# A change to a kernel

A Trainium2 kernel in Tile for eight cores. Each change is traced through the code before it is run; then its result is given, and at the end why.

## The inputs

From the reference program:

~~~python
kernel_name = 'mk_decoder_postln_d1_seqx_r4_56c701'
~~~

The reference program's inputs, by name, type and shape, before any split over the cores:

~~~text
x: bfloat16 [1, 2048, 256]
ctx_1024: bfloat16 [1, 1601, 256]
L0_attn_Wq: bfloat16 [64, 256]
L0_attn_Wk: bfloat16 [64, 256]
L0_attn_Wv: bfloat16 [64, 256]
L0_attn_Wo: bfloat16 [256, 64]
L0_xattn_Wq: bfloat16 [256, 1024]
L0_xattn_Wkv: bfloat16 [256, 2048]
L0_xattn_Wout: bfloat16 [1024, 256]
L0_xattn_bout: bfloat16 [256]
L0_ffn_w1_w: bfloat16 [1024, 256]
L0_ffn_w1_s: bfloat16 [1024]
L0_ffn_w2_w: bfloat16 [1024, 256]
L0_ffn_w2_s: bfloat16 [1024]
L0_ffn_h1_w: bfloat16 [1024, 1024]
L0_ffn_h1_s: bfloat16 [1024]
L0_ffn_h2_w: bfloat16 [1024, 1024]
L0_ffn_h2_s: bfloat16 [1024]
L0_ffn_w3_w: bfloat16 [256, 1024]
L0_ffn_w3_s: bfloat16 [256]
~~~

## The kernel

This version passes the check below.

~~~python
import numpy as np
import concourse.bass as bass
import concourse.tile as tile
from concourse import mybir
from concourse.expressions import smin
BF = mybir.dt.bfloat16
F32 = mybir.dt.float32
AF = mybir.ActivationFunctionType
OP = mybir.AluOpType
ET = mybir.EngineType
NCTX = 1601
D = 256
H = 1024
ROWS = 256
EXW = 72
def input_shard_spec():
    return {"x": (None, ("core_a", "core_b", "hbm"), None)}
def _table():
    t = np.zeros((8, 16), np.float32)
    for r in range(8):
        t[r, 0:8] = np.arange(8) < r
        for j in range(2):
            b = 2 * r + j
            start = min(128 * b, NCTX - 128)
            t[r, 8 + j] = float(128 * b - start)
            t[r, 10 + j] = float(NCTX - 128 * b)
    return t
def kernel(tc, ins, outs):
    nc = tc.nc
    out = outs[0]
    x, ctx = ins["x"], ins["ctx_1024"]
    wq, wk, wv, wo = (ins["L0_attn_W" + c] for c in "qkvo")
    xwkv, xwout, xbout = ins["L0_xattn_Wkv"], ins["L0_xattn_Wout"], ins["L0_xattn_bout"]
    w1, w2, h1, h2, w3 = (ins["L0_ffn_%s_w" % n] for n in ("w1", "w2", "h1", "h2", "w3"))
    s1, s2, sh1, sh2, s3 = (ins["L0_ffn_%s_s" % n] for n in ("w1", "w2", "h1", "h2", "w3"))
    table = nc.inline_tensor(_table(), name="rank_table")
    dep_sync = mybir.DependencyInfo(mybir.DependencyClass.Sync, mybir.DependencyReason.DATA)
    with (
        tc.sbuf_pool(name="sb", bufs=1) as sb,
        tc.psum_pool(name="ps", bufs=1) as pp,
        tc.manual_schedule(engines={ET.PE, ET.Activation, ET.DVE, ET.Pool, ET.SP}),
    ):
        def mm(name, dt=F32, tag="mm", bufs=6):
            n = 512 if dt == F32 else 1024
            return pp.tile([128, n], dt, name=name, tag=tag, bufs=bufs)
        def T(shape, dt, name, **kw):
            return sb.tile(shape, dt, name=name, **kw)
        ex = T([128, 8, EXW], BF, "ex")
        every = [T([128, 8, D], BF, "every%d" % j) for j in range(2)]
        with tc.collective(
            replica_groups=[list(range(8))], shared_outs=[ex[:]], sems=1
        ) as cc:
            xo = T([128, 2, D], BF, "xo")
            nc.sync.dma_start(out=xo[:], in_=x[0].rearrange("(j p) d -> p j d", p=128))
            wkvn = T([128, D], BF, "wkvn")
            wqn = T([64, D], BF, "wqn")
            won = T([128, 2, 64], BF, "won")
            nc.scalar.dma_start(out=wkvn[0:64, :], in_=wk[:, :])
            nc.scalar.dma_start(out=wkvn[64:128, :], in_=wv[:, :])
            nc.scalar.dma_start(out=wqn[:], in_=wq[:, :])
            nc.scalar.dma_start(out=won[:], in_=wo[:, :].rearrange("(j p) k -> p j k", p=128))
            ident = T([128, 128], BF, "ident")
            nc.vector.memset(ident[:], 0.0)
            nc.gpsimd.affine_select(out=ident[:], in_=ident[:], pattern=[[-1, 128]], compare_op=OP.not_equal,
                                    fill=1.0, base=0, channel_multiplier=1)
            cmask = T([128, 384], BF, "cmask")
            nc.vector.memset(cmask[:], 1.0)
            pid_g = nc.gpsimd.partition_id()
            tab = T([128, 16], F32, "tab")
            nc.gpsimd.dma_start(out=tab[:], in_=table[bass.ds(pid_g, 1), :].to_broadcast([128, 16]))
            dif = T([128, 128], F32, "dif")
            nc.gpsimd.iota(dif[:], pattern=[[-1, 128]], base=0, channel_multiplier=1,
                           allow_small_or_imprecise_dtypes=True)
            col = T([128, 128], F32, "col")
            nc.gpsimd.iota(col[:], pattern=[[1, 128]], base=0, channel_multiplier=0,
                           allow_small_or_imprecise_dtypes=True)
            for o in (0, 256):
                nc.gpsimd.affine_select(out=cmask[:, o : o + 128], in_=cmask[:, o : o + 128], pattern=[[1, 128]],
                                        compare_op=OP.is_ge, fill=0.0, base=0, channel_multiplier=-1)
            pid_s = nc.sync.partition_id()
            ctxa = T([128, 2, D], BF, "ctxa")
            for j in range(2):
                st = smin((pid_s * 2 + j) * 128, NCTX - 128)
                nc.sync.dma_start(out=ctxa[:, j, :], in_=ctx[0, bass.ds(st, 128), :])
            xwv = T([128, 2, H], BF, "xwv")
            nc.sync.dma_start(out=xwv[:], in_=xwkv[:, H : 2 * H].rearrange("(c p) i -> p c i", p=128))
            xwo = T([128, 8, D], BF, "xwo")
            nc.sync.dma_start(out=xwo[:], in_=xwout[:, :].rearrange("(b p) d -> p b d", p=128))
            eps = T([128, 1], F32, "eps")
            nc.vector.memset(eps[:], 1e-5)
            oner = T([1, 128], BF, "oner")
            nc.vector.memset(oner[:], 1.0)
            woT = T([65, D + 1], BF, "woT")
            nc.vector.memset(woT[:], 0.0)
            nc.vector.memset(woT[64:65, D : D + 1], 1.0)
            vo = T([128, 2, 65], BF, "vo")
            nc.vector.memset(vo[:, :, 64:65], 1.0)
            pay = T([128, EXW], BF, "pay")
            nc.vector.memset(pay[:], 0.0)
            wkvT = T([128, 2, 128], BF, "wkvT")
            wqT = T([128, 2, 64], BF, "wqT")
            xoT = T([128, 2, ROWS], BF, "xoT")
            px_ = mm("px_", BF)
            for k in range(2):
                for j in range(2):
                    nc.tensor.transpose(px_[:, k * 256 + j * 128 : k * 256 + j * 128 + 128],
                                        xo[:, j, k * 128 : k * 128 + 128], ident[:])
            nc.scalar.copy(xoT[:], px_[:, 0:512].rearrange("p (k s) -> p k s", k=2))
            pt = mm("pt", BF)
            for k in range(2):
                nc.tensor.transpose(pt[:, k * 128 : k * 128 + 128], wkvn[:, k * 128 : k * 128 + 128], ident[:])
            nc.vector.tensor_copy(wkvT[:], pt[:, 0:256].rearrange("p (k c) -> p k c", k=2))
            pt = mm("pt", BF)
            for k in range(2):
                nc.tensor.transpose(pt[:, k * 64 : k * 64 + 64], wqn[:, k * 128 : k * 128 + 128], ident[0:64, 0:64])
            nc.vector.tensor_copy(wqT[:], pt[:, 0:128].rearrange("p (k c) -> p k c", k=2))
            pk, pv = mm("pk"), mm("pv")
            for j in range(2):
                for k in range(2):
                    nc.tensor.matmul(pk[:, j * 64 : j * 64 + 64], xoT[:, k, j * 128 : j * 128 + 128],
                                     wkvT[:, k, 0:64], start=(k == 0), stop=(k == 1))
            for j in range(2):
                for k in range(2):
                    nc.tensor.matmul(pv[:, j * 64 : j * 64 + 64], xoT[:, k, j * 128 : j * 128 + 128],
                                     wkvT[:, k, 64:128], start=(k == 0), stop=(k == 1))
            ke = T([128, 128], F32, "ke")
            kr = T([128, 128], F32, "kr")
            kf = T([128, 2, 64], BF, "kf")
            nc.scalar.activation(ke[:], pk[:, 0:128], AF.Exp)
            nc.scalar.activation(kr[:], pk[:, 0:128], AF.Relu)
            nc.vector.tensor_copy(vo[:, :, 0:64], pv[:, 0:128].rearrange("p (j c) -> p j c", j=2))
            nc.vector.scalar_tensor_tensor(kf[:].rearrange("p j c -> p (j c)"), ke[:], 1.0, kr[:],
                                           op0=OP.min, op1=OP.add)
            pqk = mm("pqk")
            for i, w in enumerate((wqT, wkvT)):
                for k in range(2):
                    nc.tensor.matmul(pqk[0:64, i * 256 : i * 256 + 256], w[:, k, 0:64], xoT[:, k, :],
                                     start=(k == 0), stop=(k == 1))
            pS = mm("pS")
            for j in range(2):
                nc.tensor.matmul(pS[0:64, 0:65], kf[:, j, :], vo[:, j, :], start=(j == 0), stop=(j == 1))
            sel = T([128, 2, 128], BF, "sel")
            mmean = T([128, 2, 128], F32, "mmean")
            rm = T([128, 2], BF, "rm")
            for j in range(2):
                nc.vector.tensor_scalar(rm[:, j : j + 1], dif[:, 0:1], tab[:, 8 + j : 9 + j], None, op0=OP.is_ge)
            psum_c = mm("psum_c")
            for c in range(2):
                for j in range(2):
                    nc.tensor.matmul(psum_c[:, c : c + 1], ctxa[:, j, c * 128 : c * 128 + 128], rm[:, j : j + 1],
                                     start=(j == 0), stop=(j == 1))
            nc.vector.tensor_copy(pay[:, 66:68], psum_c[:, 0:2])
            nc.vector.tensor_copy(pay[0:64, 0:65], pS[0:64, 0:65])
            cc.remote_dma_broadcast_einops(ex[:], pay[:], remote_sem=cc.sems[0], repeat="R p f -> S p R f")
            cc.wait_inc(cc.sems[0], 16, acquire=[ex[:]])
        qe = T([64, 512], F32, "qe")
        qr = T([64, 512], F32, "qr")
        qkT = T([64, 2, ROWS], BF, "qkT")
        nc.scalar.activation(qe[:], pqk[0:64, :], AF.Exp)
        nc.scalar.activation(qr[:], pqk[0:64, :], AF.Relu)
        nc.vector.scalar_tensor_tensor(qkT[:].rearrange("p a s -> p (a s)"), qe[:], 1.0, qr[:],
                                       op0=OP.min, op1=OP.add)
        imask = T([64, 8, 64], BF, "imask")
        for r in range(8):
            nc.vector.tensor_scalar(imask[:, r, :], ident[0:64, 0:64], tab[0:64, r : r + 1], None, op0=OP.mult)
        for j in range(2):
            nc.vector.tensor_scalar(sel[:, j, :], dif[:], tab[:, 8 + j : 9 + j], None, op0=OP.is_equal)
            nc.vector.tensor_scalar(mmean[:, j, :], col[:], tab[:, 10 + j : 11 + j], 1.0 / NCTX,
                                    op0=OP.is_ge, op1=OP.mult)
        pa = mm("pa")
        nc.tensor.matmul(pa[:, 0:256], qkT[:, 1, 0:128], qkT[:, 0, :], start=True, stop=True)
        nc.tensor.matmul(pa[:, 256:384], qkT[:, 1, 128:256], qkT[:, 0, 128:256], start=True, stop=True)
        aT = T([128, 384], BF, "aT")
        nc.vector.tensor_tensor(aT[:], pa[:, 0:384], cmask[:], op=OP.mult)
        pt = mm("pt", BF)
        for k in range(2):
            nc.tensor.transpose(pt[0:64, k * 128 : k * 128 + 128], won[:, k, :], ident[:])
        nc.vector.tensor_copy(woT[0:64, 0:D], pt[0:64, 0:D])
        pc = mm("pc", tag="pc", bufs=1)
        for c in range(2):
            for j in range(2):
                nc.tensor.matmul(pc[:, c * 256 + j * 128 : c * 256 + j * 128 + 128],
                                 ctxa[:, j, c * 128 : c * 128 + 128], sel[:, j, :], start=True, stop=True)
        xwvT = T([128, 8, D], BF, "xwvT")
        for i in range(4):
            pt = mm("pt", BF)
            for b in range(2):
                ib = 2 * i + b
                for c in range(2):
                    nc.tensor.transpose(pt[:, b * 256 + c * 128 : b * 256 + c * 128 + 128],
                                        xwv[:, c, ib * 128 : ib * 128 + 128], ident[:])
            (nc.scalar.copy if i % 2 == 0 else nc.vector.tensor_copy)(
                xwvT[:, 2 * i : 2 * i + 2, :], pt[:, 0:512].rearrange("p (b c) -> p b c", b=2))
        pP = mm("pP")
        for r in range(8):
            first = nc.tensor.matmul(pP[0:64, 0:65], imask[:, r, :], ex[0:64, r, 0:65],
                                     start=(r == 0), stop=(r == 7))
        arrived = first
        S = T([64, 65], BF, "S")
        nc.vector.tensor_copy(S[:], pP[0:64, 0:65])
        meanT = T([128, 2], F32, "meanT")
        nc.vector.tensor_reduce(meanT[:], ex[:, :, 66:68].rearrange("p r c -> p c r"),
                                axis=mybir.AxisListType.X, op=OP.add)
        w1T = T([128, 2, H], BF, "w1T")
        w2T = T([128, 2, H], BF, "w2T")
        h1T = T([128, 8, H], BF, "h1T")
        h2T = T([128, 8, H], BF, "h2T")
        w3T = T([128, 8, D], BF, "w3T")
        trs = []
        for c in range(2):
            sl = slice(c * 512, (c + 1) * 512)
            for w, wT in ((w1, w1T), (w2, w2T)):
                trs.append(nc.sync.dma_start_transpose(out=wT[:, :, sl], in_=w[sl, :]))
        for w, wT in ((h1, h1T), (h2, h2T)):
            for c in range(2):
                sl = slice(c * 512, (c + 1) * 512)
                trs.append(nc.sync.dma_start_transpose(out=wT[:, :, sl], in_=w[sl, :]))
        trs.append(nc.sync.dma_start_transpose(out=w3T[:], in_=w3[:, :]))
        tc.add_manual_dep(trs[0].ins, arrived.ins.name, dep_sync, reason="remote writes have landed")
        bo = T([1, D], BF, "bo")
        nc.gpsimd.dma_start(out=bo[:], in_=xbout[None, :])
        scn = T([32, 128], BF, "scn")
        for i, s in enumerate((s1, s2, sh1, sh2)):
            nc.gpsimd.dma_start(out=scn[8 * i : 8 * i + 8, :], in_=s.rearrange("(b p) -> b p", p=128))
        s3b = T([128, D], BF, "s3b")
        nc.gpsimd.dma_start(out=s3b[:], in_=s3[None, :].to_broadcast([128, D]))
        pn = mm("pn")
        nc.tensor.matmul(pn[0:65, 0:256], vo[:, 0, :], aT[:, 0:256], start=True, stop=False)
        nc.tensor.matmul(pn[0:65, 128:256], vo[:, 1, :], aT[:, 256:384], start=False, stop=False)
        nc.tensor.matmul(pn[0:65, 0:256], S[:], qkT[:, 0, :], start=False, stop=True)
        nT = T([65, 256], BF, "nT")
        nc.vector.tensor_copy(nT[:], pn[0:65, 0:256])
        ctxT = T([128, 2, ROWS], BF, "ctxT")
        pM = mm("pM")
        for ib in range(8):
            nc.tensor.matmul(pM[:, 0:256], xwvT[:, ib, 0:128], xwo[:, ib, :], start=(ib == 0), stop=(ib == 7))
        po = []
        for j in range(2):
            p = mm("po")
            nc.tensor.matmul(p[:, 0 : D + 1], nT[:, j * 128 : j * 128 + 128], woT[:], start=True, stop=True)
            po.append(p)
        pM2 = mm("pM2")
        for ib in range(8):
            nc.tensor.matmul(pM2[:, 0:256], xwvT[:, ib, 128:256], xwo[:, ib, :], start=(ib == 0), stop=(ib == 7))
        M = T([128, 2, D], BF, "M")
        nc.scalar.copy(M[:, 0, :], pM[:, 0:256])
        nc.scalar.copy(M[:, 1, :], pM2[:, 0:256])
        x1 = [T([128, D], F32, "x1_%d" % j) for j in range(2)]
        for j in range(2):
            rd = T([128, 1], F32, "rd%d" % j)
            nc.vector.tensor_scalar(rd[:], po[j][:, D : D + 1], 1e-6, None, op0=OP.add)
            nc.vector.reciprocal(rd[:], rd[:])
            nc.vector.scalar_tensor_tensor(x1[j][:], po[j][:, 0:D], rd[:], xo[:, j, :], op0=OP.mult, op1=OP.add)
        for c in range(2):
            nc.vector.scalar_tensor_tensor(ctxT[:, c, :], mmean[:].rearrange("p j s -> p (j s)"),
                                           meanT[:, c : c + 1], pc[:, c * 256 : c * 256 + 256],
                                           op0=OP.mult, op1=OP.add)
        px = mm("px", tag="px", bufs=1)
        for j in range(2):
            for c in range(2):
                nc.tensor.matmul(px[:, j * 256 : j * 256 + 256], ctxT[:, c, j * 128 : j * 128 + 128], M[:, c, :],
                                 start=(c == 0), stop=False)
            nc.tensor.matmul(px[:, j * 256 : j * 256 + 256], oner[:], bo[:], start=False, stop=True)
        def stats(src, tag):
            st = T([128, 6], F32, tag + "st")
            mv = T([128, 2], F32, tag + "mv")
            rs = T([128, 1], F32, tag + "rs")
            nc.vector.bn_stats(st[:], src)
            nc.vector.bn_aggr(mv[:], st[:])
            nc.scalar.activation(rs[:], mv[:, 1:2], AF.Sqrt, bias=eps[:])
            return mv, rs
        st1 = [stats(x1[j][:], "a%d" % j) for j in range(2)]
        z = [T([128, D], F32, "z%d" % j) for j in range(2)]
        st2 = []
        for j in range(2):
            rs = st1[j][1]
            nc.vector.reciprocal(rs[:], rs[:])
            nc.vector.scalar_tensor_tensor(z[j][:], x1[j][:], rs[:], px[:, j * 256 : j * 256 + 256],
                                           op0=OP.mult, op1=OP.add)
            st2.append(stats(z[j][:], "b%d" % j))
        x2 = T([128, 2, D], BF, "x2")
        x2T = T([128, 2, ROWS], BF, "x2T")
        for j in range(2):
            mv, rs = st2[j]
            nc.vector.reciprocal(rs[:], rs[:])
            nc.vector.tensor_scalar(x2[:, j, :], z[j][:], mv[:, 0:1], rs[:], op0=OP.subtract, op1=OP.mult)
            pt = mm("pt", BF)
            for k in range(2):
                nc.tensor.transpose(pt[:, k * 128 : k * 128 + 128], x2[:, j, k * 128 : k * 128 + 128], ident[:])
            nc.vector.tensor_copy(x2T[:, :, j * 128 : j * 128 + 128],
                                  pt[:, 0:256].rearrange("p (k s) -> p k s", k=2))
            if j == 0:
                pt = mm("pt", BF)
                nc.tensor.transpose(pt[:, 0:32], scn[:], ident[0:32, 0:32])
                sc = T([128, 32], F32, "sc")
                nc.vector.tensor_copy(sc[:], pt[:, 0:32])
        ha = T([128, 8, ROWS], BF, "ha")
        hb = T([128, 8, ROWS], BF, "hb")
        hc = T([128, 8, ROWS], BF, "hc")
        def glu(hf):
            s = slice(hf * 128, hf * 128 + 128)
            for o in range(8):
                pg = mm("pg")
                for i, wT in enumerate((w1T, w2T)):
                    for k in range(2):
                        nc.tensor.matmul(pg[:, i * 128 : i * 128 + 128], wT[:, k, o * 128 : o * 128 + 128],
                                         x2T[:, k, s], start=(k == 0), stop=(k == 1))
                sg = T([128, 128], F32, "sg", tag="sg", bufs=3)
                nc.scalar.activation(sg[:], pg[:, 0:128], AF.Silu, scale=sc[:, o : o + 1])
                nc.vector.scalar_tensor_tensor(ha[:, o, s], pg[:, 128:256], sc[:, 8 + o : 9 + o], sg[:],
                                               op0=OP.mult, op1=OP.mult)
        def hidden(wT, src, dst, so, s):
            n = s.stop - s.start
            for o in range(8):
                ph = mm("ph")
                for k in range(8):
                    nc.tensor.matmul(ph[:, 0:n], wT[:, k, o * 128 : o * 128 + 128], src[:, k, s],
                                     start=(k == 0), stop=(k == 7))
                nc.scalar.activation(dst[:, o, s], ph[:, 0:n], AF.Gelu, scale=sc[:, so + o : so + o + 1])
        def last(cc, j):
            py = mm("py")
            for k in range(8):
                nc.tensor.matmul(py[:, 0:256], hc[:, k, j * 128 : j * 128 + 128], w3T[:, k, :],
                                 start=(k == 0), stop=(k == 7))
            x3 = T([128, D], F32, "x3", tag="x3", bufs=2)
            nc.vector.tensor_tensor(x3[:], py[:, 0:256], x2[:, j, :], op=OP.add)
            mv, rs = stats(x3[:], "c%d" % j)
            nc.vector.reciprocal(rs[:], rs[:])
            y = T([128, D], BF, "y%d" % j)
            nc.vector.tensor_scalar(y[:], x3[:], mv[:, 0:1], rs[:], op0=OP.subtract, op1=OP.mult)
            cc.remote_dma_broadcast_einops(every[j][:], y[:], remote_sem=cc.sems[j],
                                           repeat="R p f -> S p R f")
            cc.wait_inc(cc.sems[j], 16, acquire=[every[j][:]])
            nc.sync.dma_start(out=out[0].rearrange("(r j p) d -> j p r d", r=8, p=128)[j], in_=every[j][:])
        glu(0)
        glu(1)
        hidden(h1T, ha, hb, 16, slice(0, 256))
        nc.vector.tensor_tensor(w3T[:], w3T[:], s3b[:].unsqueeze(1).to_broadcast([128, 8, D]), op=OP.mult)
        with tc.collective(
            replica_groups=[list(range(8))], shared_outs=[every[0][:], every[1][:]], sems=2
        ) as cc:
            hidden(h2T, hb, hc, 24, slice(0, 128))
            last(cc, 0)
            hidden(h2T, hb, hc, 24, slice(128, 256))
            last(cc, 1)
~~~

## The check

Each version is built for the chip and then run in the instruction-level simulator with its race detector on. The run must end, and the outputs must be finite and agree with the reference within bounds. A version can fail by a data race, a semaphore race, a deadlock, NaN or inf, wrong values, a read of memory that it has not written, or a refusal by the build. The simulator fills memory that was never written with NaN and refuses most reads of bytes that still belong to an earlier tile. Tile gives a tile its slot at its first write; tiles of one tag take their slots in the order in which the code first writes them, while other ready work may be reordered; a deadlock over slots is found when the kernel is built.

## Change 1, to the kernel above

~~~diff
--- before.py
+++ after.py
@@ -8,22 +8,20 @@
 AF = mybir.ActivationFunctionType
 OP = mybir.AluOpType
 ET = mybir.EngineType
+AX = ("core_a", "core_b", "hbm")
 NCTX = 1601
 D = 256
 H = 1024
 ROWS = 256
 EXW = 72
 def input_shard_spec():
-    return {"x": (None, ("core_a", "core_b", "hbm"), None)}
+    return {"x": (None, AX, None), "L0_xattn_Wkv": (AX, None)}
 def _table():
     t = np.zeros((8, 16), np.float32)
     for r in range(8):
         t[r, 0:8] = np.arange(8) < r
-        for j in range(2):
-            b = 2 * r + j
-            start = min(128 * b, NCTX - 128)
-            t[r, 8 + j] = float(128 * b - start)
-            t[r, 10 + j] = float(NCTX - 128 * b)
+        t[r, 8] = -float(256 * r - min(256 * r, NCTX - 256))
+        t[r, 9] = float(NCTX - 256 * r)
     return t
 def kernel(tc, ins, outs):
     nc = tc.nc
@@ -34,273 +32,287 @@
     w1, w2, h1, h2, w3 = (ins["L0_ffn_%s_w" % n] for n in ("w1", "w2", "h1", "h2", "w3"))
     s1, s2, sh1, sh2, s3 = (ins["L0_ffn_%s_s" % n] for n in ("w1", "w2", "h1", "h2", "w3"))
     table = nc.inline_tensor(_table(), name="rank_table")
-    dep_sync = mybir.DependencyInfo(mybir.DependencyClass.Sync, mybir.DependencyReason.DATA)
     with (
         tc.sbuf_pool(name="sb", bufs=1) as sb,
         tc.psum_pool(name="ps", bufs=1) as pp,
         tc.manual_schedule(engines={ET.PE, ET.Activation, ET.DVE, ET.Pool, ET.SP}),
     ):
-        def mm(name, dt=F32, tag="mm", bufs=6):
-            n = 512 if dt == F32 else 1024
-            return pp.tile([128, n], dt, name=name, tag=tag, bufs=bufs)
+        def bank(i, name, dt=F32):
+            return pp.tile([128, 512 if dt == F32 else 1024], dt, name=name, tag="b%d" % i, bufs=1)
         def T(shape, dt, name, **kw):
             return sb.tile(shape, dt, name=name, **kw)
+        def transpose(dst, src, n=128):
+            nc.tensor.transpose(dst, src, ident[:, 0:n])
+        xo = T([128, 2, D], BF, "xo")
+        nc.sync.dma_start(out=xo[:], in_=x[0].rearrange("(j p) d -> p j d", p=128))
+        wn = T([128, 3, D], BF, "wn")
+        for i, w in enumerate((wk, wv, wq)):
+            nc.sync.dma_start(out=wn[0:64, i, :], in_=w[:, :])
+        xwv = T([128, H], BF, "xwv")
+        nc.sync.dma_start(out=xwv[0:32, :], in_=xwkv[:, H : 2 * H])
+        xwo = T([128, 8, D], BF, "xwo")
+        nc.sync.dma_start(out=xwo[:], in_=xwout[:, :].rearrange("(b p) d -> p b d", p=128))
+        won = T([128, 2, 128], BF, "won")
+        nc.sync.dma_start(out=won[:, :, 0:64], in_=wo[:, :].rearrange("(j p) k -> p j k", p=128))
+        bo = T([128, D], BF, "bo")
+        nc.sync.dma_start(out=bo[0:1, :], in_=xbout[None, :])
+        scn = T([128, 128], BF, "scn")
+        for i, s in enumerate((s1, s2, sh1, sh2)):
+            nc.sync.dma_start(out=scn[8 * i : 8 * i + 8, :], in_=s.rearrange("(b p) -> b p", p=128))
+        s3b = T([128, D], BF, "s3b")
+        nc.sync.dma_start(out=s3b[:], in_=s3[None, :].to_broadcast([128, D]))
+        dif = T([128, 2, ROWS], F32, "dif")
+        nc.gpsimd.iota(dif[:], pattern=[[-128, 2], [1, ROWS]], base=0, channel_multiplier=-1,
+                       allow_small_or_imprecise_dtypes=True)
+        zt = T([128, 512], BF, "zt")
+        nc.vector.memset(zt[:], 0.0)
+        eps = T([128, 1], F32, "eps")
+        nc.vector.memset(eps[:], 1e-5)
+        junk = T([128, 1], F32, "junk")
+        nc.scalar.activation(junk[:], eps[:], AF.Exp)
+        pid = nc.scalar.partition_id()
+        tab = T([128, 16], F32, "tab")
+        nc.scalar.dma_start(out=tab[:], in_=table[bass.ds(pid, 1), :].to_broadcast([128, 16]))
+        ctxa = T([128, 2, D], BF, "ctxa")
+        nc.scalar.dma_start(out=ctxa[:], in_=ctx[0, bass.ds(smin(pid * 256, NCTX - 256), 256), :].rearrange(
+            "(j p) d -> p j d", p=128))
+        nc.vector.memset(wn[64:128], 0.0)
+        ident = T([128, 128], BF, "ident")
+        nc.vector.tensor_scalar(ident[:], dif[:, 0, 0:128], 0.0, None, op0=OP.is_equal)
+        kf = T([128, 2, 128], BF, "kf")
+        nc.vector.memset(kf[:, :, 64:128], 0.0)
+        vo = T([128, 2, 65], BF, "vo")
+        nc.vector.memset(vo[:, :, 64:65], 1.0)
+        nc.vector.memset(xwv[32:128, :], 0.0)
+        imask = T([128, 8, 128], BF, "imask")
+        nc.vector.memset(imask[:], 0.0)
+        c128 = T([128, 128], BF, "c128")
+        nc.vector.memset(c128[:], 1.0 / 128)
+        ones = T([128, 256], BF, "ones")
+        nc.vector.memset(ones[:], 1.0)
+        nc.vector.memset(won[:, :, 64:128], 0.0)
+        xwvT = T([128, 384], BF, "xwvT")
+        nc.vector.memset(xwvT[:, 256:384], 0.0)
+        woT = T([65, D + 1], BF, "woT")
+        nc.vector.memset(woT[:], 0.0)
+        nc.vector.memset(woT[64:65, D : D + 1], 1.0)
+        cmask = T([128, 384], BF, "cmask")
+        nc.gpsimd.memset(scn[:], 0.0)
+        nc.gpsimd.memset(bo[:], 0.0)
         ex = T([128, 8, EXW], BF, "ex")
+        M = T([128, 2, D], BF, "M")
         every = [T([128, 8, D], BF, "every%d" % j) for j in range(2)]
+        pw = bank(7, "pw")
+        def warm(n, cols=128):
+            for _ in range(n):
+                nc.tensor.matmul(pw[:, 0:cols], zt[:, 0:128], zt[:, 0:cols], start=True, stop=True)
         with tc.collective(
-            replica_groups=[list(range(8))], shared_outs=[ex[:]], sems=1
+            replica_groups=[list(range(8))], shared_outs=[ex[:], M[:]], sems=2
         ) as cc:
-            xo = T([128, 2, D], BF, "xo")
-            nc.sync.dma_start(out=xo[:], in_=x[0].rearrange("(j p) d -> p j d", p=128))
-            wkvn = T([128, D], BF, "wkvn")
-            wqn = T([64, D], BF, "wqn")
-            won = T([128, 2, 64], BF, "won")
-            nc.scalar.dma_start(out=wkvn[0:64, :], in_=wk[:, :])
-            nc.scalar.dma_start(out=wkvn[64:128, :], in_=wv[:, :])
-            nc.scalar.dma_start(out=wqn[:], in_=wq[:, :])
-            nc.scalar.dma_start(out=won[:], in_=wo[:, :].rearrange("(j p) k -> p j k", p=128))
-            ident = T([128, 128], BF, "ident")
-            nc.vector.memset(ident[:], 0.0)
-            nc.gpsimd.affine_select(out=ident[:], in_=ident[:], pattern=[[-1, 128]], compare_op=OP.not_equal,
-                                    fill=1.0, base=0, channel_multiplier=1)
-            cmask = T([128, 384], BF, "cmask")
-            nc.vector.memset(cmask[:], 1.0)
-            pid_g = nc.gpsimd.partition_id()
-            tab = T([128, 16], F32, "tab")
-            nc.gpsimd.dma_start(out=tab[:], in_=table[bass.ds(pid_g, 1), :].to_broadcast([128, 16]))
-            dif = T([128, 128], F32, "dif")
-            nc.gpsimd.iota(dif[:], pattern=[[-1, 128]], base=0, channel_multiplier=1,
-                           allow_small_or_imprecise_dtypes=True)
-            col = T([128, 128], F32, "col")
-            nc.gpsimd.iota(col[:], pattern=[[1, 128]], base=0, channel_multiplier=0,
-                           allow_small_or_imprecise_dtypes=True)
-            for o in (0, 256):
-                nc.gpsimd.affine_select(out=cmask[:, o : o + 128], in_=cmask[:, o : o + 128], pattern=[[1, 128]],
-                                        compare_op=OP.is_ge, fill=0.0, base=0, channel_multiplier=-1)
-            pid_s = nc.sync.partition_id()
-            ctxa = T([128, 2, D], BF, "ctxa")
-            for j in range(2):
-                st = smin((pid_s * 2 + j) * 128, NCTX - 128)
-                nc.sync.dma_start(out=ctxa[:, j, :], in_=ctx[0, bass.ds(st, 128), :])
-            xwv = T([128, 2, H], BF, "xwv")
-            nc.sync.dma_start(out=xwv[:], in_=xwkv[:, H : 2 * H].rearrange("(c p) i -> p c i", p=128))
-            xwo = T([128, 8, D], BF, "xwo")
-            nc.sync.dma_start(out=xwo[:], in_=xwout[:, :].rearrange("(b p) d -> p b d", p=128))
-            eps = T([128, 1], F32, "eps")
-            nc.vector.memset(eps[:], 1e-5)
-            oner = T([1, 128], BF, "oner")
-            nc.vector.memset(oner[:], 1.0)
-            woT = T([65, D + 1], BF, "woT")
-            nc.vector.memset(woT[:], 0.0)
-            nc.vector.memset(woT[64:65, D : D + 1], 1.0)
-            vo = T([128, 2, 65], BF, "vo")
-            nc.vector.memset(vo[:, :, 64:65], 1.0)
+            warm(4, 512)
+            xoT = T([128, 2, ROWS], BF, "xoT")
+            wT = T([128, 3, 2, 64], BF, "wT")
+            px_ = [bank(k, "px_%d" % k, BF) for k in range(2)]
+            for k in range(2):
+                for j in range(2):
+                    transpose(px_[k][:, j * 128 : j * 128 + 128], xo[:, j, k * 128 : k * 128 + 128])
+            pwT = [bank(2 + i, "pwT%d" % i, BF) for i in range(3)]
+            for i in range(2):
+                for k in range(2):
+                    transpose(pwT[i][:, k * 64 : k * 64 + 64], wn[:, i, k * 128 : k * 128 + 128], 64)
+            nc.vector.tensor_copy(xoT[:, 0, :], px_[0][:, 0:256])
+            nc.scalar.copy(wT[:, 0].rearrange("p k c -> p (k c)"), pwT[0][:, 0:128])
+            nc.scalar.copy(xoT[:, 1, :], px_[1][:, 0:256])
+            nc.vector.tensor_copy(wT[:, 1].rearrange("p k c -> p (k c)"), pwT[1][:, 0:128])
+            for k in range(2):
+                transpose(pwT[2][:, k * 64 : k * 64 + 64], wn[:, 2, k * 128 : k * 128 + 128], 64)
+            warm(2)
+            pk, pv = bank(5, "pk"), bank(6, "pv")
+            for j in range(2):
+                o = pk[:, j * 64 : j * 64 + 64]
+                nc.tensor.matmul(o, c128[:], ones[:, 0:64], start=True, stop=False)
+                for k in range(2):
+                    nc.tensor.matmul(o, xoT[:, k, j * 128 : j * 128 + 128], wT[:, 0, k, :],
+                                     start=False, stop=(k == 1))
+            for j in range(2):
+                for k in range(2):
+                    nc.tensor.matmul(pv[:, j * 64 : j * 64 + 64], xoT[:, k, j * 128 : j * 128 + 128],
+                                     wT[:, 1, k, :], start=(k == 0), stop=(k == 1))
+            negone = T([128, 1], F32, "negone")
+            nc.gpsimd.memset(negone[:], -1.0)
+            ke = T([128, 128], F32, "ke")
+            nc.scalar.activation(ke[:], pk[:, 0:128], AF.Exp, bias=negone[:])
+            nc.scalar.copy(wT[:, 2].rearrange("p k c -> p (k c)"), pwT[2][:, 0:128])
+            rm = T([128, 2], BF, "rm")
+            nc.vector.tensor_copy(vo[:, :, 0:64], pv[:, 0:128].rearrange("p (j c) -> p j c", j=2))
+            nc.vector.tensor_scalar(rm[:], dif[:, :, 0], tab[:, 8:9], None, op0=OP.is_le)
+            nc.vector.scalar_tensor_tensor(kf[:, :, 0:64], ke[:].rearrange("p (j c) -> p j c", j=2), 1.0,
+                                           pk[:, 0:128].rearrange("p (j c) -> p j c", j=2),
+                                           op0=OP.min, op1=OP.max)
+            pq = bank(0, "pq")
+            for k in range(2):
+                nc.tensor.matmul(pq[0:64, 0:256], wT[:, 2, k, :], xoT[:, k, :], start=(k == 0), stop=False)
+            nc.tensor.matmul(pq[0:64, 0:256], c128[:, 0:64], ones[:], start=False, stop=True)
+            cperm = ctxa[:].rearrange("p j (R b q) -> p j b R q", b=2, q=16)
+            psum_c = bank(1, "psum_c")
+            for b in range(2):
+                for j in range(2):
+                    nc.tensor.matmul(psum_c[:, b : b + 1], cperm[:, j, b], rm[:, j : j + 1],
+                                     start=(j == 0), stop=(j == 1))
+            pS = bank(2, "pS")
+            for j in range(2):
+                nc.tensor.matmul(pS[:, 0:65], kf[:, j, :], vo[:, j, :], start=(j == 0), stop=(j == 1))
             pay = T([128, EXW], BF, "pay")
             nc.vector.memset(pay[:], 0.0)
-            wkvT = T([128, 2, 128], BF, "wkvT")
-            wqT = T([128, 2, 64], BF, "wqT")
-            xoT = T([128, 2, ROWS], BF, "xoT")
-            px_ = mm("px_", BF)
-            for k in range(2):
-                for j in range(2):
-                    nc.tensor.transpose(px_[:, k * 256 + j * 128 : k * 256 + j * 128 + 128],
-                                        xo[:, j, k * 128 : k * 128 + 128], ident[:])
-            nc.scalar.copy(xoT[:], px_[:, 0:512].rearrange("p (k s) -> p k s", k=2))
-            pt = mm("pt", BF)
-            for k in range(2):
-                nc.tensor.transpose(pt[:, k * 128 : k * 128 + 128], wkvn[:, k * 128 : k * 128 + 128], ident[:])
-            nc.vector.tensor_copy(wkvT[:], pt[:, 0:256].rearrange("p (k c) -> p k c", k=2))
-            pt = mm("pt", BF)
-            for k in range(2):
-                nc.tensor.transpose(pt[:, k * 64 : k * 64 + 64], wqn[:, k * 128 : k * 128 + 128], ident[0:64, 0:64])
-            nc.vector.tensor_copy(wqT[:], pt[:, 0:128].rearrange("p (k c) -> p k c", k=2))
-            pk, pv = mm("pk"), mm("pv")
-            for j in range(2):
-                for k in range(2):
-                    nc.tensor.matmul(pk[:, j * 64 : j * 64 + 64], xoT[:, k, j * 128 : j * 128 + 128],
-                                     wkvT[:, k, 0:64], start=(k == 0), stop=(k == 1))
-            for j in range(2):
-                for k in range(2):
-                    nc.tensor.matmul(pv[:, j * 64 : j * 64 + 64], xoT[:, k, j * 128 : j * 128 + 128],
-                                     wkvT[:, k, 64:128], start=(k == 0), stop=(k == 1))
-            ke = T([128, 128], F32, "ke")
-            kr = T([128, 128], F32, "kr")
-            kf = T([128, 2, 64], BF, "kf")
-            nc.scalar.activation(ke[:], pk[:, 0:128], AF.Exp)
-            nc.scalar.activation(kr[:], pk[:, 0:128], AF.Relu)
-            nc.vector.tensor_copy(vo[:, :, 0:64], pv[:, 0:128].rearrange("p (j c) -> p j c", j=2))
-            nc.vector.scalar_tensor_tensor(kf[:].rearrange("p j c -> p (j c)"), ke[:], 1.0, kr[:],
-                                           op0=OP.min, op1=OP.add)
-            pqk = mm("pqk")
-            for i, w in enumerate((wqT, wkvT)):
-                for k in range(2):
-                    nc.tensor.matmul(pqk[0:64, i * 256 : i * 256 + 256], w[:, k, 0:64], xoT[:, k, :],
-                                     start=(k == 0), stop=(k == 1))
-            pS = mm("pS")
-            for j in range(2):
-                nc.tensor.matmul(pS[0:64, 0:65], kf[:, j, :], vo[:, j, :], start=(j == 0), stop=(j == 1))
-            sel = T([128, 2, 128], BF, "sel")
-            mmean = T([128, 2, 128], F32, "mmean")
-            rm = T([128, 2], BF, "rm")
-            for j in range(2):
-                nc.vector.tensor_scalar(rm[:, j : j + 1], dif[:, 0:1], tab[:, 8 + j : 9 + j], None, op0=OP.is_ge)
-            psum_c = mm("psum_c")
-            for c in range(2):
-                for j in range(2):
-                    nc.tensor.matmul(psum_c[:, c : c + 1], ctxa[:, j, c * 128 : c * 128 + 128], rm[:, j : j + 1],
-                                     start=(j == 0), stop=(j == 1))
             nc.vector.tensor_copy(pay[:, 66:68], psum_c[:, 0:2])
-            nc.vector.tensor_copy(pay[0:64, 0:65], pS[0:64, 0:65])
+            nc.vector.tensor_copy(pay[:, 0:65], pS[:, 0:65])
+            nc.gpsimd.tensor_tensor(imask[:, :, 0:64], ident[:, 0:64].unsqueeze(1).to_broadcast([128, 8, 64]),
+                                    tab[:, 0:8].unsqueeze(2).to_broadcast([128, 8, 64]), op=OP.mult)
             cc.remote_dma_broadcast_einops(ex[:], pay[:], remote_sem=cc.sems[0], repeat="R p f -> S p R f")
             cc.wait_inc(cc.sems[0], 16, acquire=[ex[:]])
-        qe = T([64, 512], F32, "qe")
-        qr = T([64, 512], F32, "qr")
-        qkT = T([64, 2, ROWS], BF, "qkT")
-        nc.scalar.activation(qe[:], pqk[0:64, :], AF.Exp)
-        nc.scalar.activation(qr[:], pqk[0:64, :], AF.Relu)
-        nc.vector.scalar_tensor_tensor(qkT[:].rearrange("p a s -> p (a s)"), qe[:], 1.0, qr[:],
-                                       op0=OP.min, op1=OP.add)
-        imask = T([64, 8, 64], BF, "imask")
-        for r in range(8):
-            nc.vector.tensor_scalar(imask[:, r, :], ident[0:64, 0:64], tab[0:64, r : r + 1], None, op0=OP.mult)
-        for j in range(2):
-            nc.vector.tensor_scalar(sel[:, j, :], dif[:], tab[:, 8 + j : 9 + j], None, op0=OP.is_equal)
-            nc.vector.tensor_scalar(mmean[:, j, :], col[:], tab[:, 10 + j : 11 + j], 1.0 / NCTX,
-                                    op0=OP.is_ge, op1=OP.mult)
-        pa = mm("pa")
-        nc.tensor.matmul(pa[:, 0:256], qkT[:, 1, 0:128], qkT[:, 0, :], start=True, stop=True)
-        nc.tensor.matmul(pa[:, 256:384], qkT[:, 1, 128:256], qkT[:, 0, 128:256], start=True, stop=True)
-        aT = T([128, 384], BF, "aT")
-        nc.vector.tensor_tensor(aT[:], pa[:, 0:384], cmask[:], op=OP.mult)
-        pt = mm("pt", BF)
-        for k in range(2):
-            nc.tensor.transpose(pt[0:64, k * 128 : k * 128 + 128], won[:, k, :], ident[:])
-        nc.vector.tensor_copy(woT[0:64, 0:D], pt[0:64, 0:D])
-        pc = mm("pc", tag="pc", bufs=1)
-        for c in range(2):
-            for j in range(2):
-                nc.tensor.matmul(pc[:, c * 256 + j * 128 : c * 256 + j * 128 + 128],
-                                 ctxa[:, j, c * 128 : c * 128 + 128], sel[:, j, :], start=True, stop=True)
-        xwvT = T([128, 8, D], BF, "xwvT")
-        for i in range(4):
-            pt = mm("pt", BF)
-            for b in range(2):
-                ib = 2 * i + b
-                for c in range(2):
-                    nc.tensor.transpose(pt[:, b * 256 + c * 128 : b * 256 + c * 128 + 128],
-                                        xwv[:, c, ib * 128 : ib * 128 + 128], ident[:])
-            (nc.scalar.copy if i % 2 == 0 else nc.vector.tensor_copy)(
-                xwvT[:, 2 * i : 2 * i + 2, :], pt[:, 0:512].rearrange("p (b c) -> p b c", b=2))
-        pP = mm("pP")
-        for r in range(8):
-            first = nc.tensor.matmul(pP[0:64, 0:65], imask[:, r, :], ex[0:64, r, 0:65],
-                                     start=(r == 0), stop=(r == 7))
-        arrived = first
-        S = T([64, 65], BF, "S")
-        nc.vector.tensor_copy(S[:], pP[0:64, 0:65])
-        meanT = T([128, 2], F32, "meanT")
-        nc.vector.tensor_reduce(meanT[:], ex[:, :, 66:68].rearrange("p r c -> p c r"),
-                                axis=mybir.AxisListType.X, op=OP.add)
+            pxw = bank(3, "pxw", BF)
+            for ib in range(8):
+                transpose(pxw[:, ib * 32 : ib * 32 + 32], xwv[:, ib * 128 : ib * 128 + 128], 32)
+            nc.scalar.copy(xwvT[:, 0:256], pxw[:, 0:256])
+            qT = T([128, ROWS], BF, "qT")
+            nc.gpsimd.memset(qT[:], 0.0)
+            qe = T([64, 256], F32, "qe")
+            nc.scalar.activation(qe[:], pq[0:64, 0:256], AF.Exp, bias=negone[0:64])
+            nc.scalar.activation(junk[:], eps[:], AF.Sqrt)
+            pkT = bank(4, "pkT", BF)
+            for j in range(2):
+                transpose(pkT[:, j * 128 : j * 128 + 128], kf[:, j, :])
+            kT = T([128, ROWS], BF, "kT")
+            nc.vector.tensor_copy(kT[:], pkT[:, 0:256])
+            nc.vector.scalar_tensor_tensor(qT[0:64, :], qe[:], 1.0, pq[0:64, 0:256], op0=OP.min, op1=OP.max)
+            nc.vector.tensor_scalar(cmask[:, 0:256], dif[:, 0, 0:256], 0.0, None, op0=OP.is_ge)
+            nc.vector.tensor_scalar(cmask[:, 256:384], dif[:, 0, 0:128], 0.0, None, op0=OP.is_ge)
+            pw_ = bank(6, "pw_", BF)
+            for j in range(2):
+                transpose(pw_[:, j * 128 : j * 128 + 128], won[:, j, :])
+            pa = bank(5, "pa")
+            nc.tensor.matmul(pa[:, 0:256], kT[:, 0:128], qT[:], start=True, stop=True)
+            nc.tensor.matmul(pa[:, 256:384], kT[:, 128:256], qT[:, 128:256], start=True, stop=True)
+            aT = T([128, 384], BF, "aT")
+            nc.vector.tensor_tensor(aT[:], pa[:, 0:384], cmask[:], op=OP.mult)
+            nc.vector.tensor_copy(woT[0:64, 0:D], pw_[0:64, 0:D])
+            sel = T([128, 2, ROWS], BF, "sel")
+            nc.gpsimd.tensor_scalar(sel[:], dif[:], tab[:, 8:9], None, op0=OP.is_equal)
+            pM = bank(3, "pM")
+            for ib in range(8):
+                nc.tensor.matmul(pM[:, 0:256], xwvT[:, ib * 32 : ib * 32 + 128], xwo[:, ib, :],
+                                 start=(ib == 0), stop=(ib == 7))
+            mine = T([32, D], BF, "mine")
+            nc.scalar.copy(mine[:], pM[0:32, 0:256])
+            cc.remote_dma_broadcast_einops(M[:], mine[:], remote_sem=cc.sems[1],
+                                           repeat="R (b q) d -> S (R q) b d", sizes={"b": 2})
+            cc.wait_inc(cc.sems[1], 16, acquire=[M[:]])
         w1T = T([128, 2, H], BF, "w1T")
         w2T = T([128, 2, H], BF, "w2T")
         h1T = T([128, 8, H], BF, "h1T")
         h2T = T([128, 8, H], BF, "h2T")
         w3T = T([128, 8, D], BF, "w3T")
-        trs = []
         for c in range(2):
             sl = slice(c * 512, (c + 1) * 512)
-            for w, wT in ((w1, w1T), (w2, w2T)):
-                trs.append(nc.sync.dma_start_transpose(out=wT[:, :, sl], in_=w[sl, :]))
-        for w, wT in ((h1, h1T), (h2, h2T)):
+            for w, wT_ in ((w1, w1T), (w2, w2T)):
+                nc.sync.dma_start_transpose(out=wT_[:, :, sl], in_=w[sl, :])
+        for w, wT_ in ((h1, h1T), (h2, h2T)):
             for c in range(2):
                 sl = slice(c * 512, (c + 1) * 512)
-                trs.append(nc.sync.dma_start_transpose(out=wT[:, :, sl], in_=w[sl, :]))
-        trs.append(nc.sync.dma_start_transpose(out=w3T[:], in_=w3[:, :]))
-        tc.add_manual_dep(trs[0].ins, arrived.ins.name, dep_sync, reason="remote writes have landed")
-        bo = T([1, D], BF, "bo")
-        nc.gpsimd.dma_start(out=bo[:], in_=xbout[None, :])
-        scn = T([32, 128], BF, "scn")
-        for i, s in enumerate((s1, s2, sh1, sh2)):
-            nc.gpsimd.dma_start(out=scn[8 * i : 8 * i + 8, :], in_=s.rearrange("(b p) -> b p", p=128))
-        s3b = T([128, D], BF, "s3b")
-        nc.gpsimd.dma_start(out=s3b[:], in_=s3[None, :].to_broadcast([128, D]))
-        pn = mm("pn")
+                nc.sync.dma_start_transpose(out=wT_[:, :, sl], in_=w[sl, :])
+        nc.sync.dma_start_transpose(out=w3T[:], in_=w3[:, :])
+        pc = bank(2, "pc")
+        for b in range(2):
+            for j in range(2):
+                nc.tensor.matmul(pc[:, b * 256 : b * 256 + 256], cperm[:, j, b], sel[:, j, :],
+                                 start=(j == 0), stop=(j == 1))
+        csel = T([128, 2, ROWS], F32, "csel")
+        nc.scalar.copy(csel[:], pc[:, 0:512].rearrange("p (b s) -> p b s", b=2))
+        thr = T([128, 1], F32, "thr")
+        nc.gpsimd.tensor_tensor(thr[:], tab[:, 9:10], dif[:, 0, 0:1], op=OP.add)
+        mmean = T([128, ROWS], F32, "mmean")
+        nc.gpsimd.tensor_scalar(mmean[:], dif[:, 0, :], thr[:], 1.0 / NCTX, op0=OP.is_ge, op1=OP.mult)
+        pP = bank(4, "pP")
+        for r in range(8):
+            nc.tensor.matmul(pP[:, 0:65], imask[:, r, :], ex[:, r, 0:65], start=(r == 0), stop=(r == 7))
+        S = T([128, 65], BF, "S")
+        nc.vector.tensor_copy(S[:], pP[:, 0:65])
+        meanT = T([128, 2], F32, "meanT")
+        nc.vector.tensor_reduce(meanT[:], ex[:, :, 66:68].rearrange("p r c -> p c r"),
+                                axis=mybir.AxisListType.X, op=OP.add)
+        ctxT = T([128, 2, ROWS], BF, "ctxT")
+        cm = T([128, 2, ROWS], F32, "cm")
+        for b in range(2):
+            nc.gpsimd.tensor_scalar(cm[:, b, :], mmean[:], meanT[:, b : b + 1], None, op0=OP.mult)
+        nc.gpsimd.tensor_tensor(ctxT[:], cm[:], csel[:], op=OP.add)
+        pn = bank(0, "pn")
         nc.tensor.matmul(pn[0:65, 0:256], vo[:, 0, :], aT[:, 0:256], start=True, stop=False)
         nc.tensor.matmul(pn[0:65, 128:256], vo[:, 1, :], aT[:, 256:384], start=False, stop=False)
-        nc.tensor.matmul(pn[0:65, 0:256], S[:], qkT[:, 0, :], start=False, stop=True)
+        nc.tensor.matmul(pn[0:65, 0:256], S[:], qT[:], start=False, stop=True)
         nT = T([65, 256], BF, "nT")
-        nc.vector.tensor_copy(nT[:], pn[0:65, 0:256])
-        ctxT = T([128, 2, ROWS], BF, "ctxT")
-        pM = mm("pM")
-        for ib in range(8):
-            nc.tensor.matmul(pM[:, 0:256], xwvT[:, ib, 0:128], xwo[:, ib, :], start=(ib == 0), stop=(ib == 7))
-        po = []
+        po = [bank(5 + j, "po%d" % j) for j in range(2)]
         for j in range(2):
-            p = mm("po")
-            nc.tensor.matmul(p[:, 0 : D + 1], nT[:, j * 128 : j * 128 + 128], woT[:], start=True, stop=True)
-            po.append(p)
-        pM2 = mm("pM2")
-        for ib in range(8):
-            nc.tensor.matmul(pM2[:, 0:256], xwvT[:, ib, 128:256], xwo[:, ib, :], start=(ib == 0), stop=(ib == 7))
-        M = T([128, 2, D], BF, "M")
-        nc.scalar.copy(M[:, 0, :], pM[:, 0:256])
-        nc.scalar.copy(M[:, 1, :], pM2[:, 0:256])
+            js = slice(j * 128, j * 128 + 128)
+            nc.scalar.copy(nT[:, js], pn[0:65, js])
+            nc.tensor.matmul(po[j][:, 0 : D + 1], nT[:, js], woT[:], start=True, stop=True)
+        psc = bank(4, "psc", BF)
+        transpose(psc[:, 0:32], scn[:], 32)
+        sc = T([128, 32], F32, "sc")
+        px = [bank(3, "px0"), bank(1, "px1")]
+        for j in range(2):
+            nc.tensor.matmul(px[j][:, 0:256], ones[:, 0:128], bo[:], start=True, stop=False)
+            for b in range(2):
+                nc.tensor.matmul(px[j][:, 0:256], ctxT[:, b, j * 128 : j * 128 + 128], M[:, b, :],
+                                 start=False, stop=(b == 1))
         x1 = [T([128, D], F32, "x1_%d" % j) for j in range(2)]
-        for j in range(2):
-            rd = T([128, 1], F32, "rd%d" % j)
-            nc.vector.tensor_scalar(rd[:], po[j][:, D : D + 1], 1e-6, None, op0=OP.add)
-            nc.vector.reciprocal(rd[:], rd[:])
-            nc.vector.scalar_tensor_tensor(x1[j][:], po[j][:, 0:D], rd[:], xo[:, j, :], op0=OP.mult, op1=OP.add)
-        for c in range(2):
-            nc.vector.scalar_tensor_tensor(ctxT[:, c, :], mmean[:].rearrange("p j s -> p (j s)"),
-                                           meanT[:, c : c + 1], pc[:, c * 256 : c * 256 + 256],
-                                           op0=OP.mult, op1=OP.add)
-        px = mm("px", tag="px", bufs=1)
-        for j in range(2):
-            for c in range(2):
-                nc.tensor.matmul(px[:, j * 256 : j * 256 + 256], ctxT[:, c, j * 128 : j * 128 + 128], M[:, c, :],
-                                 start=(c == 0), stop=False)
-            nc.tensor.matmul(px[:, j * 256 : j * 256 + 256], oner[:], bo[:], start=False, stop=True)
-        def stats(src, tag):
-            st = T([128, 6], F32, tag + "st")
-            mv = T([128, 2], F32, tag + "mv")
-            rs = T([128, 1], F32, tag + "rs")
-            nc.vector.bn_stats(st[:], src)
-            nc.vector.bn_aggr(mv[:], st[:])
-            nc.scalar.activation(rs[:], mv[:, 1:2], AF.Sqrt, bias=eps[:])
-            return mv, rs
-        st1 = [stats(x1[j][:], "a%d" % j) for j in range(2)]
-        z = [T([128, D], F32, "z%d" % j) for j in range(2)]
-        st2 = []
-        for j in range(2):
-            rs = st1[j][1]
-            nc.vector.reciprocal(rs[:], rs[:])
-            nc.vector.scalar_tensor_tensor(z[j][:], x1[j][:], rs[:], px[:, j * 256 : j * 256 + 256],
-                                           op0=OP.mult, op1=OP.add)
-            st2.append(stats(z[j][:], "b%d" % j))
+        z = [T([128, D], BF, "z%d" % j) for j in range(2)]
         x2 = T([128, 2, D], BF, "x2")
         x2T = T([128, 2, ROWS], BF, "x2T")
-        for j in range(2):
-            mv, rs = st2[j]
-            nc.vector.reciprocal(rs[:], rs[:])
-            nc.vector.tensor_scalar(x2[:, j, :], z[j][:], mv[:, 0:1], rs[:], op0=OP.subtract, op1=OP.mult)
-            pt = mm("pt", BF)
+        den, e1, rs = ([T([128, 1], F32, "%s%d" % (n, j)) for j in range(2)] for n in ("den", "e1", "rs"))
+        mv = {}
+        def stats(src, tag, bias, r):
+            st = T([128, 6], F32, tag + "st")
+            mv[tag] = T([128, 2], F32, tag + "mv")
+            nc.vector.bn_stats(st[:], src)
+            nc.vector.bn_aggr(mv[tag][:], st[:])
+            nc.scalar.activation(r[:], mv[tag][:, 1:2], AF.Sqrt, bias=bias)
+        def a1(j):
+            nc.vector.tensor_scalar(den[j][:], po[j][:, D : D + 1], 1e-6, None, op0=OP.add)
+            nc.vector.scalar_tensor_tensor(x1[j][:], xo[:, j, :], den[j][:], po[j][:, 0:D], op0=OP.mult, op1=OP.add)
+            nc.vector.scalar_tensor_tensor(e1[j][:], den[j][:], 1e-5, den[j][:], op0=OP.mult, op1=OP.mult)
+            stats(x1[j][:], "a%d" % j, e1[j][:], rs[j])
+        def a2(j):
+            nc.vector.reciprocal(rs[j][:], rs[j][:])
+            nc.vector.scalar_tensor_tensor(z[j][:], x1[j][:], rs[j][:], px[j][:, 0:256], op0=OP.mult, op1=OP.add)
+            stats(z[j][:], "b%d" % j, eps[:], rs[j])
+        def a3(j):
+            nc.vector.reciprocal(rs[j][:], rs[j][:])
+            nc.vector.tensor_scalar(x2[:, j, :], z[j][:], mv["b%d" % j][:, 0:1], rs[j][:],
+                                    op0=OP.subtract, op1=OP.mult)
+            js = slice(j * 128, j * 128 + 128)
+            pt = [bank((0, 5)[j] + k * 2, "pt%d%d" % (j, k), BF) for k in range(2)]
             for k in range(2):
-                nc.tensor.transpose(pt[:, k * 128 : k * 128 + 128], x2[:, j, k * 128 : k * 128 + 128], ident[:])
-            nc.vector.tensor_copy(x2T[:, :, j * 128 : j * 128 + 128],
-                                  pt[:, 0:256].rearrange("p (k s) -> p k s", k=2))
-            if j == 0:
-                pt = mm("pt", BF)
-                nc.tensor.transpose(pt[:, 0:32], scn[:], ident[0:32, 0:32])
-                sc = T([128, 32], F32, "sc")
-                nc.vector.tensor_copy(sc[:], pt[:, 0:32])
+                transpose(pt[k][:, 0:128], x2[:, j, k * 128 : k * 128 + 128])
+            nc.scalar.copy(x2T[:, 0, js], pt[0][:, 0:128])
+            nc.vector.tensor_copy(x2T[:, 1, js], pt[1][:, 0:128])
+        a1(0)
+        a1(1)
+        nc.vector.tensor_copy(sc[:], psc[:, 0:32])
+        warm(6, 512)
+        a2(0)
+        a2(1)
+        a3(0)
+        rot = [3]
+        def nb():
+            rot[0] = (rot[0] + 1) % 7
+            return rot[0]
         ha = T([128, 8, ROWS], BF, "ha")
         hb = T([128, 8, ROWS], BF, "hb")
         hc = T([128, 8, ROWS], BF, "hc")
         def glu(hf):
             s = slice(hf * 128, hf * 128 + 128)
             for o in range(8):
-                pg = mm("pg")
+                pg = bank(nb(), "pg")
                 for i, wT in enumerate((w1T, w2T)):
                     for k in range(2):
                         nc.tensor.matmul(pg[:, i * 128 : i * 128 + 128], wT[:, k, o * 128 : o * 128 + 128],
@@ -312,27 +324,29 @@
         def hidden(wT, src, dst, so, s):
             n = s.stop - s.start
             for o in range(8):
-                ph = mm("ph")
+                ph = bank(nb(), "ph")
                 for k in range(8):
                     nc.tensor.matmul(ph[:, 0:n], wT[:, k, o * 128 : o * 128 + 128], src[:, k, s],
                                      start=(k == 0), stop=(k == 7))
                 nc.scalar.activation(dst[:, o, s], ph[:, 0:n], AF.Gelu, scale=sc[:, so + o : so + o + 1])
         def last(cc, j):
-            py = mm("py")
+            py = bank(nb(), "py")
             for k in range(8):
                 nc.tensor.matmul(py[:, 0:256], hc[:, k, j * 128 : j * 128 + 128], w3T[:, k, :],
                                  start=(k == 0), stop=(k == 7))
             x3 = T([128, D], F32, "x3", tag="x3", bufs=2)
+            r3 = T([128, 1], F32, "r3%d" % j)
             nc.vector.tensor_tensor(x3[:], py[:, 0:256], x2[:, j, :], op=OP.add)
-            mv, rs = stats(x3[:], "c%d" % j)
-            nc.vector.reciprocal(rs[:], rs[:])
+            stats(x3[:], "c%d" % j, eps[:], r3)
+            nc.vector.reciprocal(r3[:], r3[:])
             y = T([128, D], BF, "y%d" % j)
-            nc.vector.tensor_scalar(y[:], x3[:], mv[:, 0:1], rs[:], op0=OP.subtract, op1=OP.mult)
+            nc.vector.tensor_scalar(y[:], x3[:], mv["c%d" % j][:, 0:1], r3[:], op0=OP.subtract, op1=OP.mult)
             cc.remote_dma_broadcast_einops(every[j][:], y[:], remote_sem=cc.sems[j],
                                            repeat="R p f -> S p R f")
             cc.wait_inc(cc.sems[j], 16, acquire=[every[j][:]])
             nc.sync.dma_start(out=out[0].rearrange("(r j p) d -> j p r d", r=8, p=128)[j], in_=every[j][:])
         glu(0)
+        a3(1)
         glu(1)
         hidden(h1T, ha, hb, 16, slice(0, 256))
         nc.vector.tensor_tensor(w3T[:], w3T[:], s3b[:].unsqueeze(1).to_broadcast([128, 8, D]), op=OP.mult)
~~~

### Trace

1. The diff, in order.
 - Sharding and table: `L0_xattn_Wkv` becomes row-sharded; table columns 8 and 9 change meaning.
 - PSUM: `mm` gives way to `bank(i)`, tags b0..b7, bufs=1.
 - Loads: `wn`, `xwv`, `won`, `bo`, `scn` become 128-partition tiles, loaded on SP at the top; constants and memsets follow on DVE and Pool.
 - First collective: now two shared outs (`ex`, `M`), two semaphores.
 - Attention: kernel features use max/min with the +1 added by a matmul; `cperm` reorders channels.
 - Transposes: the manual dependency on `trs[0]` is removed.
 - Post-attention: `den`-scaled layer norm, `a1`/`a2`/`a3`, bank rotation `nb()`.

2. Table and selection. For r=5, 256*5=1280 is below 1345, so column 8 is 0. For r=6 it is -(1536-1345) = -191; for r=7, -447. `dif` is s-128j-p. The index 128j+p in `ctxa` must equal s+191 for r=6, so s-128j-p = -191, which is what `is_equal` tests. `rm` uses `dif[:, :, 0]` = -128j-p `is_le` -191, keeping indices from 191 up: 65 rows, and 1536+65 = 1601. For r=7 nothing is kept, since 255 < 447. `thr` is 1601-256r-p against s-p, hence s >= 65 for r=6. These agree.

3. Is the feature map still correct? `pk` receives `c128`ᵀ·`ones` = 128/128 = 1 plus the product, so it is x+1. Exp has bias -1, giving eˣ. `op0=OP.min, op1=OP.max` gives max(min(eˣ,1), x+1): x+1 for positive x, eˣ for negative. Only `pk` is a PSUM input. The j=1 `start` clears bits after j=0's group has finished, so neither partial sum is lost.

4. Cross-attention weight. Each core holds 32 rows of Wkv. `pxw[:, ib*32 : +32]` holds one transposed block; the stationary `xwvT[:, ib*32 : ib*32+128]` ends at 352 for ib=7, inside 384, and columns 256:384 are zeroed. Rows 0:32 of `pM` are correct; `mine` takes only those. Destination `(R q) b d` puts channel 32R+16b+q at partition 16R+q. `cperm[:, j, b]` lists columns as R then q with the same split, so `ctxT` and `M` contract alike.

5. Do the one-slot banks deadlock?
 - b0: `px_0`, `pq`, `pn`, `pt00`. Both reads of `pq` precede `pn` in code.
 - b1: `px_1`, `psum_c`, `px1`. b2: `pwT0`, `pS`, `pc`, `pt01`.
 - b3: `pwT1`, `pxw`, `pM`, `px0`. b4: `pwT2`, `pkT`, `pP`, `psc`.
 - b5: `pk`, `pa`, `po0`. b6: `pv`, `pw_`, `po1`. b7: `pw`, then `pt11`.
 
 `rot` starts at 3, so `glu(0)` uses banks 4,5,6,0,1,2,3,4. Bank 4's earlier tile `psc` is read by `nc.vector.tensor_copy(sc[:], psc[:, 0:32])` before that. `pt10` (bank 5) follows the o=1 tile's reads in code; `glu(1)` starts at 5 after `pt10` is copied. The last `warm(6, 512)` precedes `pt11`. Every predecessor's last access stands before the successor's first write.

6. Padded operands. `wn[64:128]`, `won[:, :, 64:128]`, `kf[:, :, 64:128]` and `xwv[32:128, :]` are zeroed only in parts that no load fills. `imask` is zeroed, then columns 0:64 are written. `ex` rows 64..127 come from `pS` with zero columns of `kf`, hence finite zeros. Legality of a write to partitions 32..127, and of a 128x64 identity for a transpose, is something the Trainium skill does not say; these remain open.

7. The two remaining pads of loaded tiles are `scn` and `bo`. Does the zeroing come before the load? The code order is
 `nc.sync.dma_start(out=bo[0:1, :], in_=xbout[None, :])`,
 then four `nc.sync.dma_start(out=scn[8 * i : 8 * i + 8, :], ...)`, and only much later
 `nc.gpsimd.memset(scn[:], 0.0)` and `nc.gpsimd.memset(bo[:], 0.0)`.
 Both memsets cover the whole tile, loaded rows included. The overlap is a write after a write, tracked in traced order, so each memset waits for the loads and then erases them. No later line writes either tile. It is therefore no race, nor an unwritten read: it is an ordered loss of data.

8. Follow it. `transpose(psc[:, 0:32], scn[:], 32)` yields zeros, so all 32 columns of `sc` are 0. In `glu`, o=0, 3 and 7 alike: Silu of 0 is 0, and `pg * 0 * 0` is 0, so `ha`=0. `hidden` gives Gelu(0)=0 for `hb` and `hc`. `py` is 0 and `x3` equals `x2`. The output is a second normalisation of `x2`, without any feed-forward term, and `px` lacks the bias. All values are finite: variance of `x2` is near 1. The size of the lost term depends on input draws that are not printed.

9. Normalisation. `x1` is scaled by `den`, and the epsilon `e1` = 1e-5·den² restores the same quotient. `z` becomes bf16, a small rounding. This closes at the `e1` line.

10. The removed dependency. The first transposes are issued after both waits in code; Tile serialises transposes against remote sends, but whether an arriving write is fenced turns on `cc` internals that are not printed. `M` and `ex` each have their own semaphore, so neither wait can be met by the other's increments.

11. Weighing. The erasure in step 7 holds on every schedule and removes the whole feed-forward branch and one bias. It raises no error and leaves finite numbers, so the forecast is a mismatch with the reference. A build refusal over the partition range or identity shape is a lesser possibility, as is a tolerance wide enough to hide the loss.

Verdict before the run: it gives wrong values (chance of passing: 14 in 100).

### Result

The version was refused by the build.

~~~text
AssertionError: Memset output 0 (xwv_108) accesses 96 partitions starting at partition 32; an SBUF/PSUM operand of a non-DMA instruction must start at partition 0 (up to 128 partitions), 64 (up to 64) or 32 or 96 (up to 32)
~~~

## Trying a fix

The message names a memset output, `xwv_108`, that starts at partition 32 and covers 96 partitions. A start at 32 permits at most 32 partitions. The change's line `nc.vector.memset(xwv[32:128, :], 0.0)` asks for 128 - 32 = 96. Step 6 left this range open. The transposes read all 128 rows and the load fills only 0:32. A repair can zero the same rows from legal starts: 32:64 and 64:128. `wn[64:128]` starts at 64 with 64 partitions and is legal. Behind the refusal stands the fault of step 7: whole-tile memsets of `scn` and `bo` follow their loads in code and erase them. They must precede the loads; partial memsets could not start at `bo`'s partition 1.

~~~diff
--- before.py
+++ after.py
@@ -56,6 +56,8 @@
         nc.sync.dma_start(out=won[:, :, 0:64], in_=wo[:, :].rearrange("(j p) k -> p j k", p=128))
         bo = T([128, D], BF, "bo")
+        nc.gpsimd.memset(bo[:], 0.0)
         nc.sync.dma_start(out=bo[0:1, :], in_=xbout[None, :])
         scn = T([128, 128], BF, "scn")
+        nc.gpsimd.memset(scn[:], 0.0)
         for i, s in enumerate((s1, s2, sh1, sh2)):
             nc.sync.dma_start(out=scn[8 * i : 8 * i + 8, :], in_=s.rearrange("(b p) -> b p", p=128))
@@ -84,5 +86,6 @@
         vo = T([128, 2, 65], BF, "vo")
         nc.vector.memset(vo[:, :, 64:65], 1.0)
-        nc.vector.memset(xwv[32:128, :], 0.0)
+        nc.vector.memset(xwv[32:64, :], 0.0)
+        nc.vector.memset(xwv[64:128, :], 0.0)
         imask = T([128, 8, 128], BF, "imask")
         nc.vector.memset(imask[:], 0.0)
@@ -98,6 +101,4 @@
         nc.vector.memset(woT[64:65, D : D + 1], 1.0)
         cmask = T([128, 384], BF, "cmask")
-        nc.gpsimd.memset(scn[:], 0.0)
-        nc.gpsimd.memset(bo[:], 0.0)
         ex = T([128, 8, EXW], BF, "ex")
         M = T([128, 2, D], BF, "M")
~~~

The two memsets cover 32 and 64 partitions from legal starts, and the loads of `bo` and `scn` now follow the zeroing, so the bias and scales survive. No tile or bank is added. What the refusal may still hide is a non-square identity in `transpose`, the stationary view `cperm[:, j, b]` in two free dimensions, or the removed order between arriving remote writes and the DMA transposes. The arithmetic recounts correctly, so a pass is somewhat more likely than not. Chance of passing: 66 in 100.

The patched version was refused by the build.

~~~text
   AssertionError: matmul: the stationary operand (lhsT) lowers to [[512, 128], [32, 8], [1, 16]], which must be a [K, M] pattern with exactly one free dimension (got 3 dims including the partition dim); slice or rearrange lhsT so its free dims merge (the compiler back end: "RHS AP can only have one free dimension")
~~~

### A second try, on top of the first

The first refusal is gone; another that it hid now shows. The stationary operand lowers to `[[512, 128], [32, 8], [1, 16]]`: `cperm[:, j, b]` has R stepping 32 eight times and q stepping 1 sixteen times. As 16 * 1 is not 32, they cannot merge, and this stationary operand gets one free dimension. The change's `cperm = ...` line causes this for `psum_c` and `pc`. A repair must give one step and keep `ctxT` in `M`'s channel order. Let partition 16R+q, block b hold channel 32R+2q+b = 2(16R+q)+b: `cperm` then steps 2, 128 times. Each core must therefore load local row 2q+b of its 32 rows at partition 16b+q of `xwv`. The broadcast stays as it is, and the DRAM side does the permuting.

~~~diff
--- before.py
+++ after.py
@@ -50,5 +50,7 @@
             nc.sync.dma_start(out=wn[0:64, i, :], in_=w[:, :])
         xwv = T([128, H], BF, "xwv")
-        nc.sync.dma_start(out=xwv[0:32, :], in_=xwkv[:, H : 2 * H])
+        for b in range(2):
+            nc.sync.dma_start(out=xwv[16 * b : 16 * b + 16, :],
+                              in_=xwkv[:, H : 2 * H].rearrange("(q b) i -> b q i", b=2)[b])
         xwo = T([128, 8, D], BF, "xwo")
         nc.sync.dma_start(out=xwo[:], in_=xwout[:, :].rearrange("(b p) d -> p b d", p=128))
@@ -155,5 +157,5 @@
                 nc.tensor.matmul(pq[0:64, 0:256], wT[:, 2, k, :], xoT[:, k, :], start=(k == 0), stop=False)
             nc.tensor.matmul(pq[0:64, 0:256], c128[:, 0:64], ones[:], start=False, stop=True)
-            cperm = ctxa[:].rearrange("p j (R b q) -> p j b R q", b=2, q=16)
+            cperm = ctxa[:].rearrange("p j (c b) -> p j b c", b=2)
             psum_c = bank(1, "psum_c")
             for b in range(2):
~~~

Both uses of `cperm[:, j, b]` now have one free dimension of 128 columns, and `psum_c`, `pc` and `M` share channel 2p+b at partition p. The two loads fill partitions 0:16 and 16:32, clear of both memsets. No PSUM bank is added. Still untested are the einops form of the second broadcast, the Pool operations with broadcast operands, and the race detector's view of the transposes after the removed dependency. These keep the chance short of certain. Chance of passing: 73 in 100.

The patched version passed the check.

The pass confirms the split memset, the reordered zeroing and the new channel order together; none was run alone, nor on a chip. The patch cures the faults and keeps the change. It gives up one `xwv` load of 32 consecutive rows for two of alternating rows, and the `bo` and `scn` loads now wait for Pool memsets. "Each core must therefore load" is too strong: a permuted copy of `ctxa` would also give one step.

## Why change 1 failed

The start-partition limit comes from the builder's message. It binds non-DMA operands, so the load of `xwv` was free of it. Before the change that load filled all 128 partitions and no memset touched the tile.

The second refusal adds a rule: outside `perf_mode=DoubleRow`, a stationary operand is a partition dimension and, once the free dimensions that can merge are merged, one free dimension, which may be strided. Before, `ctxa[:, j, c * 128 : c * 128 + 128]` was one contiguous run. For `bo` and `scn` the later of two ordered writes is what stays.

On a chip. The build refuses this version, so no program exists and nothing reaches a chip.

The trace in hindsight. Step 6 met the first place and stopped short. It left the write to partitions 32..127 open, and step 11 ranked refusal as "a lesser possibility". The printed slice gives the start and the length, which with the builder's rule decide the case. A build refusal comes before any wrong value, so an open legality question deserved first place.

Step 4 checked the order of the channels in `cperm` and matched it to `M`, but did not count the free dimensions of the operand. The second refusal lay there. The other legality question of step 6, the 128x64 identity, is settled for the check: those transposes are unchanged in the patched version, which passed.

Steps 7 and 8 found a real further fault in the printed order: the memsets of `scn` and `bo` follow the loads and erase them. The build refused the version first, so the wrong values were never run. In the patched version both memsets stand before the loads. The numbers of steps 2 and 5 recount correctly. Step 1 is loose where it says that all five load tiles "become 128-partition tiles": `xwv` and `won` had 128 partitions before the change, and only their free dimensions changed. Step 6 is loose where it calls `ex` rows 64..127 zeros: that holds for columns 0:65, which `pP` reads, but columns 66:68 of those rows carry the context sums from `psum_c`.

To carry over. When a tile is partly loaded by DMA and the rest is filled by a compute instruction, check that fill's start partition and count. The rule holds for every SBUF or PSUM operand of a compute instruction: this builder allows up to 128 partitions from 0, 64 from 64 and 32 from 32 or 96, and no other start. Check as well that a whole-tile memset stands before the load and not after it. When channels are reordered by a view, count the free dimensions that the view leaves in a stationary operand once those that can merge are merged: outside `perf_mode=DoubleRow`, only one is allowed.
